# A change to a kernel

A Trainium2 kernel in raw Bass. Each change is traced through the code before it is run; then its result is given, and at the end why.

## The inputs

From the reference program:

~~~python
kernel_name = 'mk_gnn_preln_d2_gnn_r8_0325d6'
~~~

The reference program's inputs, by name, type and shape:

~~~text
x: float32 [6250, 256]
src: int32 [100000]
dst: int32 [100000]
edge_type_2: int32 [100000]
edge_weight: float32 [100000]
L0_gnn_gat_W: float32 [256, 256]
L0_gnn_att_src: float32 [4, 64]
L0_gnn_att_dst: float32 [4, 64]
L0_gnn_gat_bias: float32 [256]
L0_gnn_prelu1_a: float32 [256]
L0_gnn_Wq: float32 [256, 256]
L0_gnn_bq: float32 [256]
L0_gnn_Wk: float32 [256, 256]
L0_gnn_bk: float32 [256]
L0_gnn_Wv: float32 [256, 256]
L0_gnn_bv: float32 [256]
L0_gnn_Wskip: float32 [256, 256]
L0_gnn_bskip: float32 [256]
L0_gnn_prelu2_a: float32 [256]
L1_gnn_W_src: float32 [256, 256]
L1_gnn_W_dst: float32 [256, 256]
L1_gnn_att_src: float32 [2, 8, 32]
L1_gnn_att_dst: float32 [2, 8, 32]
L1_gnn_bias: float32 [256]
L1_gnn_ln1_g: float32 [256]
L1_gnn_ln1_b: float32 [256]
L1_gnn_ln2_g: float32 [256]
L1_gnn_ln2_b: float32 [256]
L1_gnn_ffn_W1: float32 [1024, 256]
L1_gnn_ffn_b1: float32 [1024]
L1_gnn_ffn_W2: float32 [256, 1024]
L1_gnn_ffn_b2: float32 [256]
~~~

## The kernel

This version passes the check below. Parts that the changes do not touch are left out, as marked.

~~~python
import concourse.bass as bass
from concourse import mybir
from contextlib import ExitStack
F32 = mybir.dt.float32
I32 = mybir.dt.int32
BF16 = mybir.dt.bfloat16
ALU = mybir.AluOpType
ACT = mybir.ActivationFunctionType
DVE_ENGINE = mybir.EngineType.DVE
PE_ENGINE = mybir.EngineType.PE
P = 128
N = 6250
E = 100000
D = 256
NB = (N + P - 1) // P
# ... lines 16 to 18 left out
G = 16
HALF = G // 2
VISITS = NT + NB - 1
NBATCH = (VISITS + G - 1) // G
# ... lines 23 to 27 left out
SEG = 3 * P + 1
ARENA = 10400
BIG = 1e30
DST_SCALE = 1e30
FAR = 1000.0
H0, H2, FFN = 4, 8, 1024
W0 = D + 2 * H0
W1 = D + 4
W2 = D + 4 * H2
WA = D + 2 * H2
WQ = D + 2
EPS = 1e-5
BIGW = ARENA + NB * 3 * WQ // 2
class Sems:
    def __init__(self, nc, ctx, prefix):
        self.nc, self.prefix, self.made = nc, prefix, {}
        ctx.callback(self.clear)
    def __getitem__(self, name):
        if name not in self.made:
            self.made[name] = self.nc.alloc_semaphore(f"{self.prefix}_{name}")
        return self.made[name]
    def clear(self):
        self.nc.clear_and_free_semaphores(list(self.made.values()))
        self.nc.all_engine_barrier()
class Chain:
    def __init__(self, eng, sem):
        self.eng, self.sem, self.n = eng, sem, 0
    def step(self, ins):
        self.n += 1
        ins.then_inc(self.sem, 1)
        self.eng.wait_ge(self.sem, self.n)
def wait_apart(eng, sem, value, reg):
    if isinstance(value, int):
        eng.wait_ge(sem, value)
    else:
        eng.reg_mov(reg, value)
        eng.wait_ge(sem, 1)
        eng.wait_ge(sem, reg)
def spread(ap, n):
    return ap.unsqueeze(2).to_broadcast([ap.shape[0], ap.shape[1], n])
def constants(nc, m):
    with ExitStack() as ctx:
        S = Sems(nc, ctx, "const")
        block = ctx.enter_context(nc.Block())
        @block.gpsimd
        def _(pool):
            nc.gpsimd.iota(m.iota[:, :], [[1, P]], base=0, channel_multiplier=0,
                           allow_small_or_imprecise_dtypes=True).then_inc(S["iota"], 1)
            nc.gpsimd.iota(m.pcol[:, :], [[0, 1]], base=0, channel_multiplier=1,
                           allow_small_or_imprecise_dtypes=True).then_inc(S["iota"], 1)
            nc.gpsimd.iota(m.ints[:, :], [[-G, HB]], base=0, channel_multiplier=1).then_inc(S["iota"], 1)
        @block.vector
        def _(dve):
            c = Chain(dve, S["dve"])
            nc.vector.memset(m.half[:, :], -0.5)
            nc.vector.memset(m.ones[:, :], 1.0)
            nc.vector.memset(m.ends[:, :], 0.0)
            nc.vector.memset(m.joined[:, :], 0.0)
            nc.vector.memset(m.joins[:, :, :], 0.0)
            nc.vector.memset(m.runs[:, :], -BIG)
            dve.wait_ge(S["iota"], 3)
            nc.vector.tensor_scalar(m.first_row[:, :], m.ints[:, :], 0, None, ALU.is_equal)
            c.step(nc.vector.tensor_scalar(m.ident[:, :], m.iota[:, :], m.pcol[:, 0:1], None, ALU.is_equal))
            nc.vector.tensor_copy(m.ident16[:, :], m.ident[:, :])
class Phase:
    def __init__(self, m, name, heads, table, width, summed, keys, ring):
        self.name, self.H, self.R = name, heads, heads * G
        self.table, self.W, self.WS = table, width, summed
        self.keys = keys
        self.dot = name == "attn"
        self.typed = name == "typed"
        self.ring = ring
        self.masked_at = {"gat": 2, "attn": 7, "typed": 3}[name]
        self.max_at = {"gat": 10, "attn": 13, "typed": 11}[name]
        self.X = m.big[:, 0:ring * width].rearrange("p (v w) -> p v w", w=width)
        self.tab = m.tab_of(keys)
DOT_AHEAD = 25
VISIT_END = NBATCH * G
LEAD = 2 * G
QUARTER = 4
# ... lines 108 to 113 stand in the diff
    ps = m.psum
    groups = RING // QUARTER
    SB = 3 if ph.dot else 4
    exp_banks = (3, 4, 5)
    per_bank = G if not ph.typed else G // 2
    def sum_ps(v):
        return ps[:, v % SB, 0:ph.WS]
    def expanded_at(g):
        return ps[:, 4 + g // per_bank, (g % per_bank) * 3 * K:(g % per_bank + 1) * 3 * K]
    logit_ps = ps[0:R, 6, 0:P]
    max_ps = ps[:, 6, P:P + R]
    grow_ps = ps[:, 6, 2 * P:2 * P + H]
    logit, shifted, raw = m.logit[:, 0:R], m.shifted[:, 0:R], m.raw[:, 0:R]
    def by_head(ap):
        return ap.rearrange("p (h g) -> p h g", h=H)
    def by_visit(ap):
        return ap.rearrange("p (h g) -> p g h", h=H)
    def column(k, a):
        return m.tables[:, k % TB, a * G:(a + 1) * G]
    def onehot_at(v):
        return m.onehots[:, v % 4, :] if ph.dot else m.onehots[:, v % 8, :]
    hot = 2 if ph.dot else HOT
    def onehot_t(k):
        return m.onehot_t[:, k % 2, :] if ph.dot else m.hot_ring.bitcast(BF16)[:, k % HOT, :]
    turned_onehots = ps[:, 7, 0:4 * P]
# ... lines 139 to 146 stand in the diff
        def batch_at(v):
            k, g = (v + G) // G, v % G
            return k if 0 <= k < NBATCH else None, g
        @block.sync
        def _(sp):
            def load_tables(k):
                if k >= TB:
                    if ph.dot:
                        sp.wait_ge(S["distance"], (k + 1 - TB) * G)
                    sp.wait_ge(S["dotted" if ph.dot else "scaled"], (k + 1 - TB) * G)
                sp.dma_start(m.tables[:, k % TB, :], dram.tables[k, :, :]).then_inc(S[f"tables{k % TB}"], 16)
            def load_onehots(k):
                if k >= hot:
                    if ph.dot:
                        sp.wait_ge(S["expanded"], (k - 1) * G)
                    else:
                        sp.wait_ge(S["onehots_turned"], (k + 1 - HOT) * 4)
                sp.dma_start(onehot_t(k), dram.onehot_t[k, :, :]).then_inc(S[f"onehot_t{k % hot}"], 16)
            def load_positions(k):
                if k >= 2:
                    sp.wait_ge(S["onehot_t"], k - 1)
                sp.dma_start(m.rel_row.bitcast(BF16)[:, k % 2, :], dram.rel16[k * G * P:(k + 1) * G * P].rearrange("(a n) -> a n", a=1).to_broadcast([P, G * P])).then_inc(S[f"positions{k % 2}"], 16)
            def store_onehots(k):
                sp.wait_ge(S["onehot_t"], k + 1)
                sp.dma_start(dram.onehot_t[k, :, :], onehot_t(k)).then_inc(S[f"onehot_stored{k % HOT}"], 16)
            def load_segments(k):
                if k >= 2:
                    sp.wait_ge(S["maxes"], k - 1)
                sp.dma_start(m.seg[0:R, k % 2, :], dram.segs[k * G:(k + 1) * G, :].unsqueeze(0).to_broadcast([H, G, SEG])).then_inc(S[f"segments{k % 2}"], 16)
                sp.dma_start(m.joins[0:RQ:32, k % 2, :], dram.joins[k:k + 1, :, :, :].rearrange("k a t g -> k (a t g)").to_broadcast([RQ // 32, 4 * 2 * G])).then_inc(S[f"joins{k % 2}"], 16)
            load_tables(0)
            load_tables(1)
            load_ahead = {"gat": load_positions, "attn": load_onehots, "typed": load_onehots}[ph.name]
            ahead = {"gat": 1, "attn": 0, "typed": 3}[ph.name]
            for k in range(ahead):
                load_ahead(k)
            for k in range(NBATCH):
                if k + ahead < NBATCH:
                    load_ahead(k + ahead)
                load_segments(k)
                if k + 2 < NBATCH:
                    load_tables(k + 2)
                if ph.name == "gat":
                    store_onehots(k)
            if ph.name == "gat":
                for i in range(HOT):
                    sp.wait_ge(S[f"onehot_stored{i}"], 16 * ((NBATCH - i + HOT - 1) // HOT))
        @block.gpsimd
        def _(pool):
            for v in range(VISIT_END):
                k, g = divmod(v, G)
                if g == 0:
                    pool.wait_ge(S[f"tables{k % TB}"], (k // TB + 1) * 16)
                if v >= RING:
# ... lines 201 to 206 stand in the diff
                act.wait_ge(S["shifted"], k + 1)
                if k:
                    act.wait_ge(S["rescaled"], k)
                nc.scalar.activation(m.shrink[:, 0:H], grow_ps, ACT.Exp, scale=m.first_hot[:, k:k + 1]).then_inc(S["shrink"], 1)
                if ph.dot:
                    nc.scalar.activation(m.weight[:, k % 2, 0:G], shifted, ACT.Exp).then_inc(S["weights"], 1)
                    act.wait_ge(S["weights"], k + 1)
                    nc.scalar.activation(m.neg_weight[:, k % 2, 0:G], m.weight[:, k % 2, 0:G], ACT.Copy, scale=-1.0).then_inc(S["neg"], 1)
                    act.wait_ge(S["neg"], k + 1)
                else:
                    nc.scalar.activation(rows_at(k)[:, :, D:D + H], by_visit(shifted), ACT.Exp).then_inc(S["weights"], 1)
            def distance(v):
                k, g = divmod(v, G)
                if g == 0:
                    act.wait_ge(S[f"tables{k % TB}"], (k // TB + 1) * 16)
                if v >= SB + 1:
                    act.wait_ge(S["added"], v - SB)
                nc.scalar.activation(m.dist[:, v % 4, :], m.iota[:, :], ACT.Abs, scale=-1.0,
# ... lines 225 to 231 stand in the diff
                act.wait_ge(S[f"positions{k % 2}"], (k // 2 + 1) * 16)
                at = m.rel_row.bitcast(BF16)[:, k % 2, :]
                nc.scalar.activation(at, at, ACT.Abs, scale=-1.0, bias=m.pcol[:, 0:1]).then_inc(S["spacing"], 1)
            def transposed_onehot(k):
                act.wait_ge(S["spacing"], k + 1)
                if k >= HOT:
                    act.wait_ge(S["onehots_turned"], (k + 1 - HOT) * 4)
                    act.wait_ge(S[f"onehot_stored{k % HOT}"], k // HOT * 16)
                nc.scalar.activation(onehot_t(k), m.rel_row.bitcast(BF16)[:, k % 2, :], ACT.Relu, scale=-1.0, bias=m.ones[:, 0:1]).then_inc(S["onehot_t"], 1)
            def copy_onehots(j):
                act.wait_ge(S["onehots_turned"], j + 1)
                if j >= 2:
                    act.wait_ge(S["summed"], 4 * (j - 1))
                at = j % 2 * 4
# ... lines 246 to 254 stand in the diff
                k, g = batch_at(v)
                if k is not None and g == weigh_at:
                    weigh(k)
                if ph.name == "gat" and v // G + 3 < NBATCH:
                    if v % G == 2:
                        spacing(v // G + 3)
                    if v % G == 6:
                        transposed_onehot(v // G + 3)
        @block.tensor
        def _(pe):
            def block_of(v, n):
                return nc.values_load_multi_w_load_instructions(
                    m.blocks[0:1, v:v + n], engines=[PE_ENGINE], min_val=0, max_val=NB - 1,
                    skip_runtime_bounds_check_because="visits() keeps them within the blocks")[1]
            def expand(v, blk):
                k, g = divmod(v, G)
                if g == 0:
                    if ph.name == "gat":
                        pe.wait_ge(S["onehot_t"], k + 1)
                    else:
                        pe.wait_ge(S[f"onehot_t{k % hot}"], (k // hot + 1) * 16)
                    if not ph.dot and k:
                        pe.wait_ge(S["taken"], k)
                spreading = onehot_t(k)[:, g * P:(g + 1) * P]
                if ph.dot:
                    if v >= 3:
                        pe.wait_ge(S["dotted"], v - 2)
                    for s in range(3):
                        last = nc.tensor.matmul(ps[:, exp_banks[v % 3], 0:K], spreading, ph.tab[:, bass.ds(blk, 1), s, :].rearrange("p a k -> p (a k)"),
                                                start=(s == 0), stop=(s == 2))
                    last.then_inc(S["expanded"], 1)
                    return
                last = nc.tensor.matmul(expanded_at(g), spreading, ph.tab[:, bass.ds(blk, 1), :, :].rearrange("p a s k -> p (a s k)"), start=True, stop=True)
                if g == G - 1:
                    last.then_inc(S["expanded"], 1)
            def turn_onehots(j):
                if j:
                    pe.wait_ge(S["onehots"], j)
                for i in range(4):
                    k, g = divmod(4 * j + i, G)
                    last = nc.tensor.matmul(turned_onehots[:, i * P:(i + 1) * P], onehot_t(k)[:, g * P:(g + 1) * P], m.ident16[:, :], start=True, stop=True)
                last.then_inc(S["onehots_turned"], 1)
            def turn_logits(k):
                pe.wait_ge(S["logits"], k + 1)
                if k:
                    pe.wait_ge(S["shrink"], k)
                nc.tensor.transpose(logit_ps, logit, m.ident[:, :]).then_inc(S["turned"], 1)
            def turn_max(k):
                pe.wait_ge(S["growth"], k + 1)
                nc.tensor.matmul(grow_ps, m.ones[0:R, :], m.growth[0:R, 0:H], start=True, stop=True)
                nc.tensor.transpose(max_ps, m.seg_max[0:R, :], m.ident[0:R, 0:R]).then_inc(S["max_turned"], 1)
            blks = ()
            for v in range(-2 * LEAD, VISIT_END):
                if ph.dot:
                    u = v + DOT_AHEAD + 1
                    if 0 <= u < VISIT_END:
                        if u % 4 == 0:
                            blks = block_of(u, 4)
                        expand(u, blks[u % 4])
                else:
                    k, g = (v + 2 * G) // G, v % G
                    for i in range(EXPAND_AT[g], EXPAND_AT[g + 1]) if 0 <= k < NBATCH else ():
                        if i % 4 == 0:
                            blks = block_of(k * G + i, 4)
                        expand(k * G + i, blks[i % 4])
# ... lines 320 to 326 stand in the diff
                if not ph.dot and v % 4 == 0 and 0 <= v + 4 < VISIT_END:
                    turn_onehots((v + 4) // 4)
                k, g = batch_at(v)
                if k is not None:
                    if g == ph.masked_at + 1:
                        turn_logits(k)
                    if g == ph.max_at:
                        turn_max(k)
        @block.vector
        def _(dve):
            seg_bias, first_b, last_b = (lambda k: m.seg[0:R, k % 2, 0:P + 1]), (lambda k: m.seg[0:R, k % 2, P + 1:2 * P + 1]), (lambda k: m.seg[0:R, k % 2, 2 * P + 1:SEG])
            ahead, local, with_first, seg_max = m.ahead[0:R, :], m.local[0:R, :], m.with_first[0:R, :], m.seg_max[0:R, :]
            def joins(k):
                return m.joins[0:RQ, k % 2, :].rearrange("p (a n) -> p a n", a=4)
            def blocks_of(k):
                return nc.values_load_multi_w_load_instructions(
                    m.blocks[0:1, k * G:(k + 1) * G], engines=[DVE_ENGINE], min_val=0, max_val=NB - 1,
                    skip_runtime_bounds_check_because="visits() keeps them within the blocks")[1]
            def dot(v):
                dve.wait_ge(S["expanded"], v + 1)
                if v % QUARTER == 0:
                    landed(dve, v)
                if v % G == 0 and v:
                    dve.wait_ge(S["logits"], v // G)
# ... lines 351 to 356 stand in the diff
                    landed(dve, k * G + q)
                if ph.typed:
                    parts = ps[:, 4:6, 0:8 * 3 * K].rearrange("p a (g s k) -> p a g s k", s=3, k=K)
                    both = m.both.rearrange("p (a g) k -> p a g k", a=2)
                    own = rows_at(k).rearrange("p (a g) w -> p a g w", a=2)[:, :, :, D:D + 2 * H]
                    nc.vector.tensor_tensor(both, own, parts[:, :, :, 0, :], ALU.add).then_inc(S["with_high"], 1)
                    return
                parts = ps[:, 4, 0:G * 3 * K].rearrange("p (g s k) -> p g s k", s=3, k=K)
                nc.vector.tensor_tensor(by_visit(raw), rows_at(k)[:, :, D:D + H], parts[:, :, 0, :], ALU.add).then_inc(S["with_high"], 1)
            def add_part(k, s, after, done):
                dve.wait_ge(S[after], k + 1)
                if ph.typed:
                    parts = ps[:, 4:6, 0:8 * 3 * K].rearrange("p a (g s k) -> p a g s k", s=3, k=K)
                    both = m.both.rearrange("p (a g) k -> p a g k", a=2)
                    nc.vector.tensor_tensor(both, both, parts[:, :, :, s, :], ALU.add).then_inc(S[done], 1)
                    return
                parts = ps[:, 4, 0:G * 3 * K].rearrange("p (g s k) -> p g s k", s=3, k=K)
                nc.vector.tensor_tensor(by_visit(raw), by_visit(raw), parts[:, :, s, :], ALU.add).then_inc(S[done], 1)
            def middle_part(k):
                add_part(k, 1, "with_high", "with_middle")
            def low_part(k):
                add_part(k, 2, "with_middle", "taken")
            def type_zero(k):
                dve.wait_ge(S["taken"], k + 1)
                nc.vector.tensor_copy(by_visit(raw), m.both[:, :, 0:H]).then_inc(S["type_zero"], 1)
            def type_one(k):
                dve.wait_ge(S["type_zero"], k + 1)
                nc.vector.copy_predicated(by_visit(raw), column(k, 4).bitcast(I32).unsqueeze(2).to_broadcast([P, G, H]), m.both[:, :, H:2 * H]).then_inc(S["type_one"], 1)
            def leaky(k):
                dve.wait_ge(S["type_one" if ph.typed else "taken"], k + 1)
                nc.vector.scalar_tensor_tensor(raw, raw, 0.2, raw, ALU.mult, ALU.max).then_inc(S["leaky"], 1)
            def masked(k):
                if ph.dot:
                    dve.wait_ge(S["dotted"], (k + 1) * G)
                    nc.vector.tensor_tensor(logit, raw, column(k, 2), ALU.add).then_inc(S["logits"], 1)
                else:
                    dve.wait_ge(S["leaky"], k + 1)
                    mask = column(k, 2).unsqueeze(1).to_broadcast([P, H, G])
                    nc.vector.tensor_tensor(by_head(logit), by_head(raw), mask, ALU.add).then_inc(S["logits"], 1)
            def scan_ahead(k):
                dve.wait_ge(S["turned"], k + 1)
                dve.wait_ge(S[f"segments{k % 2}"], (k // 2 + 1) * 16)
                if k:
                    dve.wait_ge(S["joined"], k)
                nc.vector.tensor_tensor_scan(ahead, seg_bias(k)[:, 0:P], logit_ps, m.joined_t[0:R, (k + 1) % 2, 64:65], ALU.add, ALU.max).then_inc(S["ahead"], 1)
            def scan_back(k):
                dve.wait_ge(S["ahead"], k + 1)
                nc.vector.tensor_tensor_scan(local[:, ::-1], seg_bias(k)[:, 1:P + 1][:, ::-1], ahead[:, ::-1], -BIG, ALU.add, ALU.max).then_inc(S["local"], 1)
            def ends(k):
                dve.wait_ge(S["local"], k + 1)
                nc.vector.tensor_copy(m.ends[0:R, 0:64].rearrange("p (a n) -> p a n", a=2)[:, :, 0:1],
                                      local[:, 0:P:P - 1].unsqueeze(2)).then_inc(S["ends"], 1)
            def turn_ends(k):
                dve.wait_ge(S["ends"], k + 1)
                nc.vector.transpose(m.ends_t[0:RQ, :], m.ends[0:RQ, :]).then_inc(S["ends_turned"], 1)
            def run_scans(k):
                dve.wait_ge(S["ends_turned"], k + 1)
                dve.wait_ge(S[f"joins{k % 2}"], (k // 2 + 1) * 16)
                nc.vector.tensor_tensor_scan(m.runs[0:RQ, 1:33], joins(k)[:, 0, :], m.ends_t[0:RQ, 32:64], -BIG, ALU.add, ALU.max).then_inc(S["runs"], 1)
                nc.vector.tensor_tensor_scan(m.runs[0:RQ, 33:65][:, ::-1], joins(k)[:, 1, :][:, ::-1], m.ends_t[0:RQ, 0:32][:, ::-1], -BIG, ALU.add, ALU.max).then_inc(S["runs"], 1)
            def from_others(k):
                dve.wait_ge(S["runs"], 2 * k + 2)
                nc.vector.tensor_tensor(m.outer[0:RQ, :].rearrange("p (a n) -> p a n", a=2),
                                        m.runs[0:RQ, 0:68].rearrange("p (a n) -> p a n", a=2)[:, :, 0:32], joins(k)[:, 2:4, :], ALU.add).then_inc(S["outer"], 1)
            def join(k):
                dve.wait_ge(S["outer"], k + 1)
                nc.vector.tensor_tensor(m.joined[0:RQ, 0:64].rearrange("p (a n) -> p a n", a=2), m.outer[0:RQ, :].rearrange("p (a n) -> p a n", a=2),
                                        m.runs[0:RQ, 1:65].rearrange("p (a n) -> p a n", a=2)[:, ::-1, :], ALU.max).then_inc(S["inner"], 1)
            def carry(k):
                dve.wait_ge(S["inner"], k + 1)
                nc.vector.tensor_copy(m.joined[0:RQ, 64:96].rearrange("p (h g) -> p h g", h=2),
                                      m.joined[0:RQ, 32:64].rearrange("p (h g) -> p h g", h=2)[:, :, G - 1:G].to_broadcast([RQ, 2, G])).then_inc(S["carry"], 1)
            def turn_joined(k):
                dve.wait_ge(S["carry"], k + 1)
                nc.vector.transpose(m.joined_t[0:RQ, k % 2, :], m.joined[0:RQ, :]).then_inc(S["joined"], 1)
            def join_first(k):
                dve.wait_ge(S["joined"], k + 1)
                nc.vector.scalar_tensor_tensor(with_first, first_b(k), m.joined_t[0:R, k % 2, 0:1], local, ALU.add, ALU.max).then_inc(S["with_first"], 1)
                nc.vector.tensor_tensor(m.grown[0:R, :], m.joined_t[0:R, (k + 1) % 2, 64:65], m.joined_t[0:R, k % 2, 0:1], ALU.subtract).then_inc(S["shrunk"], 1)
            def join_last(k):
                dve.wait_ge(S["with_first"], k + 1)
                nc.vector.scalar_tensor_tensor(seg_max, last_b(k), m.joined_t[0:R, k % 2, 32:33], with_first, ALU.add, ALU.max).then_inc(S["maxes"], 1)
                dve.wait_ge(S["shrunk"], k + 1)
                nc.vector.tensor_scalar(m.growth[0:R, 0:H], m.first_row[0:R, 0:H], m.grown[0:R, 0:1], m.cont[0:R, k:k + 1], ALU.mult, ALU.mult).then_inc(S["growth"], 1)
            def shift(k):
                dve.wait_ge(S["max_turned"], k + 1)
                if not ph.dot:
                    nc.vector.tensor_tensor(rows_at(k)[:, :, D + H:D + 2 * H], by_visit(max_ps), spread(column(k, 3), H), ALU.mult)
                nc.vector.tensor_tensor(shifted, logit, max_ps, ALU.subtract).then_inc(S["shifted"], 1)
            def edge_scale(k):
# ... lines 447 to 452 stand in the diff
                if g == 0:
                    if ph.typed:
                        dve.wait_ge(S["edge_scale"], k + 1)
                    else:
# ... lines 457 to 465 stand in the diff
                    dve.wait_ge(S["added"], k * G)
                if ph.dot:
                    row = m.acc[:, bass.ds(blk * WA, ph.WS)]
                    nc.vector.tensor_scalar(row, row, m.shrink[:, 0:1], None, ALU.mult).then_inc(S["rescaled"], 1)
                    return
                row = m.acc[:, bass.ds(blk * WA, D)].rearrange("p (h c) -> p h c", h=H)
                den = m.acc[:, bass.ds(blk * WA + D, H)]
                nc.vector.tensor_tensor(row, row, spread(m.shrink[:, 0:H], D // H), ALU.mult)
                nc.vector.tensor_tensor(den, den, m.shrink[:, 0:H], ALU.mult).then_inc(S["rescaled"], 1)
            def add(v, blk):
                dve.wait_ge(S["summed"], v + 1)
                if v % G == 0:
                    dve.wait_ge(S["rescaled"], v // G + 1)
                elif ph.dot or v >= VISIT_END - 3:
                    dve.wait_ge(S["added"], v)
                row = m.acc[:, bass.ds(blk * WA, ph.WS)]
                nc.vector.tensor_tensor(row, row, sum_ps(v), ALU.add).then_inc(S["added"], 1)
            c = ph.masked_at
            summing = {"gat": [(0, 0, source_logits), (0, 1, middle_part), (1, 0, low_part), (1, 1, leaky), (c, 0, masked)],
                       "attn": [(c - 1, 1, masked)],
                       "typed": [(0, 0, source_logits), (0, 1, middle_part), (1, 0, low_part), (1, 1, type_zero), (2, 0, type_one), (2, 1, leaky), (c, 0, masked)]}[ph.name]
            chain = [(c + 3, 0, scan_ahead), (c + 3, 0, scan_back), (c + 3, 1, ends), (c + 3, 1, turn_ends), (c + 4, 0, run_scans), (c + 4, 0, from_others),
                     (c + 4, 1, join), (c + 4, 1, carry), (c + 5, 0, turn_joined), (c + 5, 0, join_first), (c + 5, 1, join_last), (c + 7, 0, shift)]
            parts = summing + (chain if ph.dot else [
                (c + 3, 0, scan_ahead), (c + 3, 1, scan_back), (c + 4, 0, ends), (c + 4, 1, turn_ends), (c + 5, 0, run_scans), (c + 5, 1, from_others),
                (c + 6, 0, join), (c + 6, 1, carry), (c + 7, 0, turn_joined), (c + 7, 1, join_first), (c + 8, 0, join_last),
                (c + 10, 0, shift)])
            nc.vector.memset(m.acc[:, :], 0.0).then_inc(S["cleared"], 1)
            nc.vector.memset(m.joined_t[:, 1, 64:65], -BIG).then_inc(S["cleared"], 1)
            dve.wait_ge(S["cleared"], 2)
            blks = ()
            for v in range(-3 * G, VISIT_END + 1):
                if not ph.dot and 0 <= v + 2 < VISIT_END:
# ... lines 499 to 504 stand in the diff
                for at, place, part in parts:
                    if k is not None and (at, place) == (g, 0):
                        part(k)
                if 0 <= v < VISIT_END and v % G == 0:
                    last_blk, blks = (blks[G - 1] if v else None), blocks_of(v // G)
                if v >= 1:
                    add(v - 1, last_blk if v % G == 0 and v < VISIT_END else blks[(v - 1) % G])
                for at, place, part in parts:
                    if k is not None and (at, place) == (g, 1):
                        part(k)
                if v >= 0 and v % G == 0 and v < VISIT_END:
                    rescale(v // G, blks[0])
class Space:
    def __init__(self, tensor, at=0):
        self.tensor, self.at = tensor, at
    def take(self, *shape):
        n = 1
        for s in shape:
            n *= s
        ap = self.tensor[:, self.at:self.at + n]
        self.at += n
        assert self.at <= self.tensor.shape[1], self.at
        if len(shape) == 2:
            ap = ap.rearrange("p (a b) -> p a b", a=shape[0])
        if len(shape) == 3:
            ap = ap.rearrange("p (a b c) -> p a b c", a=shape[0], b=shape[1])
        return ap
U = 4
def node_blocks(eng, *stages):
    last = max(lag for lag, _ in stages)
    start = last + U
    start += (NB - start) % U
    def turn(i, r):
        for lag, stage in stages:
            b = i - lag
            if not isinstance(b, int) or 0 <= b < NB:
                stage(b, (r - lag) % U)
    for i in range(start):
        turn(i, i)
    with eng.Fori(0, (NB - start) // U) as j:
        for r in range(start, start + U):
            turn(j * U + r, r)
    for i in range(NB, NB + last):
        turn(i, i)
def landed(eng, sem, b, p):
    eng.wait_ge(sem, (b - p) * (16 // U) + 16)
def vacated(eng, sem, b, p, buffers=U):
    if not (isinstance(b, int) and b < buffers):
        eng.wait_ge(sem, (b - p) * (16 // buffers))
def all_landed(eng, S, name):
    for p in range(U):
        eng.wait_ge(S[f"{name}{p}"], 16 * ((NB - p + U - 1) // U))
def use(eng, sem, b, ahead=0):
    if isinstance(b, int):
        if b - ahead >= 0:
            eng.wait_ge(sem, b - ahead + 1)
    else:
        eng.wait_ge(sem, b + (1 - ahead))
def as_row(v, n=P):
    return v.rearrange("(a n) -> a n", a=1).to_broadcast([n, v.shape[0]])
def rows_of(t, b, width=None):
    return t[bass.ds(b * P, P), 0:(width or t.shape[1])]
def head_mask_into(nc, m, chain, mask, C, heads):
    shift = {64: 6, 32: 5}[C]
    a = m.head_int[:, 0:2 * heads].rearrange("p (c h) -> p c h", c=2)
    chain.step(nc.vector.tensor_scalar(a, a, shift, None, ALU.arith_shift_right))
    chain.step(nc.vector.tensor_scalar(mask, a, 0, None, ALU.is_equal))
def split3(c, nc, part, value, rest):
    c.step(nc.vector.tensor_copy(part(0), value))
    c.step(nc.vector.tensor_tensor(rest, value, part(0), ALU.subtract))
    c.step(nc.vector.tensor_copy(part(1), rest))
    c.step(nc.vector.tensor_tensor(part(2), rest, part(1), ALU.subtract))
def layernorm_stats(nc, dve, S, x, st, b, idle, tag="ln"):
    nc.vector.bn_stats(st[:, 0:6], x).then_inc(S[tag + "_stats"], 1)
    wait_apart(dve, S[tag + "_stats"], b + 1, idle)
    nc.vector.bn_aggr(st[:, 6:8], st[:, 0:6]).then_inc(S[tag + "_aggr"], 1)
    use(dve, S[tag + "_aggr"], b)
    nc.vector.tensor_scalar(st[:, 8:9], st[:, 7:8], EPS, None, ALU.add).then_inc(S[tag + "_var"], 1)
def inverse_root(nc, pool, S, m, st, b, tag="ln"):
    use(pool, S[tag + "_var"], b)
    nc.gpsimd.tensor_tensor(st[:, 9:10], st[:, 8:9], m.half[:, :], ALU.pow).then_inc(S[tag + "_rstd"], 1)
def visits_and_nodes_in(nc, m, args, dram):
# ... lines 587 to 589 left out
    before = [v_.take(NV // 2).bitcast(BF16) for _ in range(2)]
# ... lines 591 to 605 left out
    x, h, hT, row, st, rest = n_.take(U, D), n_.take(U, D), n_.take(2, D), n_.take(U, W0), n_.take(U, 10), n_.take(NB, H0)
# ... lines 607 to 612 left out
    with ExitStack() as ctx:
        S = Sems(nc, ctx, "first")
# ... lines 615 to 666 left out
        def _(pool):
# ... lines 668 to 671 left out
            def records(c):
                pool.indirect_dma_start(rec[c], None, dram.edges, bass.IndirectOffsetOnAxis(ap=tile_i[:, c:c + 1], axis=0)).then_inc(S[f"rec{c}"], 16)
                pool.indirect_dma_start(wrec[c], None, dram.weights, bass.IndirectOffsetOnAxis(ap=tile_i[:, c:c + 1], axis=0)).then_inc(S[f"wrec{c}"], 16)
            step = iter(range(STEPS))
            nc.gpsimd.iota(v_idx, [[P, VC]], base=0, channel_multiplier=1,
                           allow_small_or_imprecise_dtypes=True).then_inc(S["iota"], 1)
            nc.gpsimd.iota(v_row, [[1, NV]], base=0, channel_multiplier=0,
                           allow_small_or_imprecise_dtypes=True).then_inc(S["iota"], 1)
            nc.gpsimd.iota(m.head_int[:, 0:2 * H0], [[P, 2], [-64, H0]], base=0, channel_multiplier=1).then_inc(S["iota"], 1)
# ... lines 681 to 695 left out
        def _(act):
# ... lines 697 to 702 left out
            def copy_row(b):
                if 0 <= b < NB:
# ... lines 705 to 708 left out
                    nc.scalar.activation(row[:, b % U, :], ps[:, 2 + b % 2, 0:W0], ACT.Copy).then_inc(S["row"], 1)
            def store(b):
                if 0 <= b < NB:
                    act.wait_ge(S["row"], b + 1)
                    act.dma_start(dram.t0[b * P:(b + 1) * P, :], row[:, b % U, :]).then_inc(S[f"row_stored{b % U}"], 16)
# ... lines 714 to 735 left out
        def _(pe):
# ... lines 737 to 744 left out
            def project(b):
                if 0 <= b < NB:
# ... lines 747 to 749 left out
                    if b >= 2:
                        pe.wait_ge(S["row"], b - 1)
# ... lines 752 to 762 left out
            def turn_chunk(c):
                pe.wait_ge(S["chunk"], c + 1)
                pe.wait_ge(S[f"wrec{c}"], 16)
                if c == 0:
                    pe.wait_ge(S["summed"], 1)
# ... lines 768 to 804 left out
        def _(dve):
# ... lines 806 to 821 left out
            def own_logits(b):
                if 0 <= b < NB:
                    dve.wait_ge(S["row"], b + 1)
                    nc.vector.tensor_copy(m.self_logit[:, b, 0:2 * H0], row[:, b % U, D:W0]).then_inc(S["self"], 1)
# ... lines 826 to 835 left out
            dve.wait_ge(S["iota"], 3)
# ... lines 837 to 839 left out
            dve.wait_ge(S["last_dst"], 16 * sum(c * P < NT for c in range(VC)))
# ... lines 841 to 845 left out
                nc.vector.tensor_scalar(before[c % 2], v_row, v_end[:, c:c + 1], None, ALU.is_gt).then_inc(S["before"], 1)
# ... lines 847 to 864 left out
            nc.vector.tensor_copy(blk128, t_idx).then_inc(S["summed"], 1)
            c_.step(nc.vector.tensor_tensor(blk, v_idx, t_idx, ALU.subtract))
            c_.step(nc.vector.tensor_scalar(blk, blk, float(NB - 1), None, ALU.min))
            dve.wait_ge(S["summed"], 1)
# ... lines 869 to 908 left out
            nc.vector.tensor_tensor(same, first, lastd, ALU.is_equal)
            nc.vector.memset(outs, 0.0)
            nc.vector.tensor_scalar(bias0, first, prev[:, 0:1], BIG, ALU.is_equal, ALU.mult)
            c_.step(nc.vector.tensor_tensor(cont, first, prev, ALU.is_equal))
# ... lines 913 to 927 left out
            c_.step(nc.vector.tensor_scalar(m.first_hot[:, :], ps[:, 4, KB:KB + NBATCH], m.pcol[:, 0:1], None, ALU.is_equal))
def acc_rows(m, b, at, n):
    return m.acc[:, bass.ds(b * WA + at, n)]
def by_heads(ap, H):
    return ap.rearrange("p (h c) -> p h c", h=H)
def one(ap):
    return ap.rearrange("p a k -> p (a k)")
def share_tiles(sp_, H):
    return sp_.take(NB, H), sp_.take(NB, H)
# ... lines 937 to 940 left out
def head_shares(nc, m, dve, S, H, src_at, dst_at, eps, t, keep, own, meanwhile=None):
    acc = m.acc[:, :].rearrange("p (b w) -> p b w", b=NB)
    den, top = acc[:, :, D:D + H], acc[:, :, D + H:D + 2 * H]
    src, dst = m.self_logit[:, :, src_at:src_at + H], m.self_logit[:, :, dst_at:dst_at + H]
# ... lines 945 to 960 left out
    nc.vector.tensor_tensor(own, t[4], t[0], ALU.mult).then_inc(S["own_share"], 1)
# ... lines 962 to 968 left out
def nodes_mid(nc, m, args, dram, sp_):
    KW = D + 1
    keep, own = share_tiles(sp_, H0)
# ... lines 972 to 981 left out
    with ExitStack() as ctx:
        S = Sems(nc, ctx, "mid")
# ... lines 984 to 987 left out
        def _(sp):
            def load(b, p):
                use(sp, S["own"], b, U)
# ... lines 991 to 1003 left out
        def _(pool):
            def own_bias(b, p):
                use(pool, S["own"], b)
# ... lines 1007 to 1011 left out
        def _(act):
            def own_rows(b, p):
                landed(act, S[f"h{p}"], b, p)
                use(act, S["joined"], b, 2)
                for q in range(H0):
                    at = slice(q * (D // H0), (q + 1) * (D // H0))
                    last = nc.scalar.activation(t2[:, p % 2, at], h[:, p, at], ACT.Copy, scale=one(own[:, bass.ds(b, 1), q:q + 1]))
                last.then_inc(S["own"], 1)
# ... lines 1020 to 1075 left out
        def _(dve):
            def spread_bias():
                dve.wait_ge(S["bq"], 16)
                nc.vector.tensor_copy(bqs, spread(bq, P)).then_inc(S["bqs"], 1)
            def output(b, p):
                use(dve, S["x1"], b, U)
                nc.vector.tensor_tensor(by_heads(t1[:, p, :], H0), by_heads(acc_rows(m, b, 0, D), H0), spread(one(keep[:, bass.ds(b, 1), :]), D // H0), ALU.mult).then_inc(S["kept"], 1)
# ... lines 1083 to 1111 left out
            head_shares(nc, m, dve, S, H0, 0, H0, 1e-16, t, keep, own, spread_bias)
            dve.wait_ge(S["keep_share"], 1)
            node_blocks(dve, (5, low_part), (4, less_high), (3, biased), (1, activate), (0, output))
def nodes_between(nc, m, args, dram, sp_):
# ... lines 1116 to 1123 left out
    row, st = sp_.take(2, W2), sp_.take(U, 10)
# ... lines 1125 to 1127 left out
    with ExitStack() as ctx:
        S = Sems(nc, ctx, "between")
# ... lines 1130 to 1142 left out
        def _(pool):
            nc.gpsimd.iota(m.head_int[:, 0:2 * H2], [[P, 2], [-32, H2]], base=0, channel_multiplier=1).then_inc(S["iota"], 1)
# ... lines 1145 to 1151 left out
        def _(act):
# ... lines 1153 to 1175 left out
            def copy_row(b, p):
# ... lines 1177 to 1179 left out
                nc.scalar.activation(row[:, p % 2, :], ps[:, 6 + p % 2, 0:W2], ACT.Copy).then_inc(S["row"], 1)
            def store(b, p):
                use(act, S["row"], b)
                act.dma_start(rows_of(dram.t2, b), row[:, p % 2, :]).then_inc(S[f"row_stored{p % 2}"], 16)
# ... lines 1184 to 1195 left out
        def _(pe):
# ... lines 1197 to 1226 left out
            def project(b, p):
                use(pe, S["hT"], b)
                use(pe, S["row"], b, 2)
# ... lines 1230 to 1237 left out
        def _(dve):
# ... lines 1239 to 1268 left out
            def own_logits(b, p):
                use(dve, S["row"], b)
                nc.vector.tensor_copy(m.self_logit[:, bass.ds(b, 1), :], row[:, p % 2, D:W2].unsqueeze(1)).then_inc(S["self"], 1)
# ... lines 1272 to 1276 left out
            dve.wait_ge(S["iota"], 1)
# ... lines 1278 to 1286 left out
def nodes_ffn(nc, m, args, dram, sp_):
    FC = FFN // P
    keep, own = share_tiles(sp_, H2)
# ... lines 1290 to 1300 left out
    with ExitStack() as ctx:
        S = Sems(nc, ctx, "ffn")
        block = ctx.enter_context(nc.Block())
        @block.sync
        def _(sp):
            def load(b, p):
                use(sp, S["own"], b, U)
# ... lines 1308 to 1321 left out
        def _(pool):
            def own_rows(b, p):
# ... lines 1324 to 1328 left out
                nc.gpsimd.tensor_tensor(by_heads(t2[:, p % 2, :], H2), by_heads(xs[:, p, :], H2), spread(one(own[:, bass.ds(b, 1), :]), D // H2), ALU.mult).then_inc(S["own"], 1)
                use(pool, S["own"], b)
# ... lines 1331 to 1405 left out
        def _(dve):
            idle = dve.alloc_register("ffn_idle")
            def attention(b, p):
                use(dve, S["z"], b, 2)
                nc.vector.tensor_tensor(by_heads(t1[:, p % 2, :], H2), by_heads(acc_rows(m, b, 0, D), H2), spread(one(keep[:, bass.ds(b, 1), :]), D // H2), ALU.mult).then_inc(S["kept"], 1)
# ... lines 1411 to 1441 left out
            head_shares(nc, m, dve, S, H2, 0, 2 * H2, 0.0, t, keep, own)
# ... lines 1443 to 1446 left out
def build_program(nc, x, edges, weights, gat_W, att_src0, att_dst0, gat_bias, prelu1, Wq_t, bq, Wk_t, Wv, bv, Wskip, bskip, prelu2,
# ... lines 1448 to 1454 left out
    dram.edges, dram.weights = edges, weights
    with ExitStack() as ctx:
# ... lines 1457 to 1461 left out
        dram.onehot_t = dr("onehots", [NBATCH, P, G * P], BF16)
# ... lines 1463 to 1485 left out
        m.iota, m.pcol, m.ident = sb("iota", [P, P]), sb("pcol", [P, 1]), sb("ident", [P, P])
# ... lines 1487 to 1493 left out
        m.onehots = sb("onehots_or_distances", [P, 8, P])
        m.dist = m.onehots[:, 4:8, :]
# ... lines 1496 to 1501 left out
        m.both, m.edge_scale = sb("both", [P, G, 2 * HB]), sb("edge_scale", [P, G, HB])
        m.weight, m.neg_weight = sb("weight", [P, 2, G]), sb("neg_weight", [P, 2, G])
# ... lines 1504 to 1511 left out
        edge_pass(nc, m, dram, Phase(m, "typed", H2, dram.t2, W2, WA, 2 * H2, 48))
        nodes_ffn(nc, m, args, dram, Space(m.arena))
_INS = ["x", "edges", "weights", "L0_gnn_gat_W", "L0_gnn_att_src", "L0_gnn_att_dst", "L0_gnn_gat_bias", "L0_gnn_prelu1_a",
# ... lines 1515 to 1517 left out
def kernel(**inputs):
# ... lines 1519 to 1528 left out
    given["weights"] = tiled(given["edge_weight"], 0)
# ... lines 1530 to 1546 left out
~~~

## The check

Each version is built for the chip and then run in the instruction-level simulator with its race detector on. The run must end, and the outputs must be finite and agree with the reference within bounds. A version can fail by a data race, a semaphore race, a deadlock, NaN or inf, wrong values, a read of memory that it has not written, or a refusal by the build. The simulator fills memory that was never written with NaN and refuses most reads of bytes that still belong to an earlier tile.

## Change 1, to the kernel above

~~~diff
--- before.py
+++ after.py
@@ -108,6 +108,11 @@
 TB = 5
 HOT = 6
 EXPAND_AT = (0, 0, 0, 2, 3, 4, 6, 7, 8, 10, 11, 12, 14, 15, 16, 16, 16)
+LATE = VISIT_END - LEAD
+def of_other(v):
+    return v >= LATE and v % 3 > 0
+def others_until(v):
+    return sum(of_other(u) for u in range(v))
 def edge_pass(nc, m, dram, ph):
     H, R, X, K, RING = ph.H, ph.R, ph.X, ph.keys, ph.ring
     RQ = max(R, 32)
@@ -139,8 +144,17 @@
     def rows_at(k):
         at = k * G % RING
         return X[:, at:at + G, :]
+    def heads_of(v):
+        return X[:, v % RING, 0:D].rearrange("p (h c) -> p h c", h=H)
+    def row_weights(v):
+        return m.edge_scale[:, v % G, 0:H] if ph.typed else X[:, v % RING, D:D + H]
     with ExitStack() as ctx:
         S = Sems(nc, ctx, ph.name)
+        def ready(eng, own, v):
+            if of_other(v):
+                eng.wait_ge(S["other"], others_until(v + 1))
+            else:
+                eng.wait_ge(S[own], v + 1 - others_until(v))
         block = ctx.enter_context(nc.Block())
         def landed(eng, v):
             eng.wait_ge(S[f"rows{v // QUARTER % groups}"], (v // RING + 1) * QUARTER * 16)
@@ -201,6 +215,11 @@
                     pool.wait_ge(S["summed"], v - RING + 1)
                 pool.indirect_dma_start(X[:, v % RING, :], None, ph.table,
                                         bass.IndirectOffsetOnAxis(ap=column(k, 0)[:, g:g + 1].bitcast(I32), axis=0)).then_inc(S[f"rows{v // QUARTER % groups}"], 16)
+            for v in range(LATE, VISIT_END):
+                if not ph.dot and of_other(v):
+                    k, g = divmod(v, G)
+                    pool.wait_ge(S["edge_scale" if ph.typed else "weights"], k + 1)
+                    nc.gpsimd.tensor_tensor(heads_of(v), heads_of(v), spread(row_weights(v), D // H), ALU.mult).then_inc(S["other"], 1)
         @block.scalar
         def _(act):
             def weigh(k):
@@ -225,7 +244,7 @@
                                      bias=column(k, 1)[:, g:g + 1]).then_inc(S["distance"], 1)
             def onehot(v):
                 k, g = divmod(v, G)
-                act.wait_ge(S["distance"], v + 1)
+                act.wait_ge(S["distance"], v + 1 - others_until(v))
                 nc.scalar.activation(m.onehots[:, v % 4, :], m.dist[:, v % 4, :], ACT.Relu,
                                      scale=m.neg_weight[:, k % 2, g:g + 1], bias=m.weight[:, k % 2, g:g + 1]).then_inc(S["onehot"], 1)
             def spacing(k):
@@ -246,9 +265,9 @@
                 nc.scalar.activation(m.onehots[:, at:at + 4, :], turned_onehots.rearrange("p (v n) -> p v n", n=P), ACT.Copy).then_inc(S["onehots"], 1)
             weigh_at = G - 1 if ph.dot else G - 2
             for v in range(-3 * G, VISIT_END):
-                if ph.dot and 0 <= v + 1 < VISIT_END:
+                if ph.dot and 0 <= v + 1 < VISIT_END and not of_other(v + 1):
                     distance(v + 1)
-                if ph.dot and v >= 0:
+                if ph.dot and v >= 0 and not of_other(v):
                     onehot(v)
                 if not ph.dot and v % 4 == 1 and 0 <= v + 3 < VISIT_END:
                     copy_onehots((v + 3) // 4)
@@ -320,7 +339,9 @@
                 if v >= 0:
                     if not ph.dot and v % 4 == 0:
                         pe.wait_ge(S["onehots"], v // 4 + 1)
-                    pe.wait_ge(S["onehot" if ph.dot else "scaled"], v + 1)
+                    ready(pe, "onehot" if ph.dot else "scaled", v)
+                    if v >= LATE - 1:
+                        pe.wait_ge(S["added"], v + 1 - SB)
                     if ph.dot and v == VISIT_END - 1:
                         pe.wait_ge(S["added"], v + 1 - SB)
                     nc.tensor.matmul(sum_ps(v), onehot_at(v), X[:, v % RING, 0:ph.WS], start=True, stop=True).then_inc(S["summed"], 1)
@@ -351,6 +372,12 @@
                 nc.vector.tensor_tensor_reduce(out=m.junk[:, v % 3, 0:K], in0=ps[:, exp_banks[v % 3], 0:K], in1=X[:, v % RING, 0:K], scale=1.0,
                                                scalar=0.0, op0=ALU.mult, op1=ALU.add,
                                                accum_out=m.raw[:, v % G:v % G + 1]).then_inc(S["dotted"], 1)
+            def other_onehot(v):
+                k, g = divmod(v, G)
+                if g == 1 or v == LATE + 1:
+                    dve.wait_ge(S["neg"], k + 1)
+                dve.wait_ge(S["summed"], v - 3)
+                nc.vector.tensor_scalar(m.onehots[:, v % 4, :], m.iota[:, :], column(k, 1)[:, g:g + 1], m.weight[:, k % 2, g:g + 1], ALU.is_equal, ALU.mult).then_inc(S["other"], 1)
             def source_logits(k):
                 dve.wait_ge(S["expanded"], k + 1)
                 for q in range(0, G, QUARTER):
@@ -447,6 +474,8 @@
                 if not ph.typed:
                     return
                 dve.wait_ge(S["weights"], k + 1)
+                if others_until(k * G):
+                    dve.wait_ge(S["other"], others_until(k * G))
                 nc.vector.tensor_tensor(m.edge_scale[:, :, 0:H], rows_at(k)[:, :, D:D + H], spread(column(k, 5), H), ALU.mult).then_inc(S["edge_scale"], 1)
             def scale_rows(v):
                 k, g = divmod(v, G)
@@ -457,9 +486,8 @@
                         dve.wait_ge(S["weights"], k + 1)
                 if v >= 4:
                     dve.wait_ge(S["added"], v - 3)
-                row = X[:, v % RING, 0:D].rearrange("p (h c) -> p h c", h=H)
-                w = m.edge_scale[:, g, 0:H] if ph.typed else X[:, v % RING, D:D + H]
-                nc.vector.tensor_tensor(row, row, spread(w, D // H), ALU.mult).then_inc(S["scaled"], 1)
+                if not of_other(v):
+                    nc.vector.tensor_tensor(heads_of(v), heads_of(v), spread(row_weights(v), D // H), ALU.mult).then_inc(S["scaled"], 1)
             def rescale(k, blk):
                 dve.wait_ge(S["shrink"], k + 1)
                 if k:
@@ -499,6 +527,8 @@
                     if (v + 2) % G == 0:
                         edge_scale((v + 2) // G)
                     scale_rows(v + 2)
+                if ph.dot and v + 1 < VISIT_END and of_other(v + 1):
+                    other_onehot(v + 1)
                 if ph.dot and 0 <= v + DOT_AHEAD < VISIT_END:
                     dot(v + DOT_AHEAD)
                 k, g = batch_at(v)
~~~

### Trace

1. The hunks in order.
 - Constants: `LATE = VISIT_END - LEAD`, `of_other`, `others_until`.
 - Helpers: `heads_of`, `row_weights`, and `ready`, which waits on `other` or on the phase's own semaphore.
 - Pool: after its gathers, late row scaling in gat and typed, increments `other`.
 - `onehot`: the `distance` target drops by `others_until(v)`. The ACT loop skips `distance` and `onehot` for other visits.
 - PE: `ready`, plus an `added` wait from `LATE - 1` on.
 - DVE: new `other_onehot`, writing `m.onehots[:, v % 4, :]`. `edge_scale` gains an `other` wait, `scale_rows` skips other visits, and the loop calls `other_onehot(v + 1)`.

2. Numbers. `NB` = 49. The line that sets `NT` is left out; 100000 edges over 128 give 782 tiles. Then `VISITS` = 830, `NBATCH` = 52, `VISIT_END` = 832, `LATE` = 800. `of_other(v)` asks `v % 3 > 0`. 800 = 3·266 + 2, so 800 is an other visit, 801 is not, 802 and 803 are, 804 is not. In batch 51, 816 is not and 817 is. Should `NT` count one more edge per node (831), `LATE` would be 848, and 848 % 3 is also 2, so the pattern at the first late visits is the same.

3. Do the counts in `ready` match the producers? For a non-other v, the own increments up to and including v number v + 1 - others_until(v). For v = 799 that is 800. For v = 801 it is 802 - 1 = 801, and `scaled` has 800 from 0..799 plus one for 801. For v = 800, `others_until(801)` = 1. The last visit, 831 = 3·277, is not other; its target equals the total own increments. The counts agree, and `distance` in `onehot` uses the same formula.

4. Do other users of `scaled` and `distance` still get enough? `load_tables` waits for at most (51 + 1 - 5)·16 = 752, below 800, where own increments are still one per visit. These waits are all met.

5. Can Pool starve the gathers or be starved? Its new loop comes after all gathers. In typed, `RING` is 48, and gather 831 needs `summed` ≥ 784, which covers visits before `LATE`. The gat ring size is in a left-out line; any ring of 32 or more asks at most 800, which no other visit feeds. Pool then waits for `weights` or `edge_scale` 51. DVE issues `edge_scale(50)` at loop v = 798, before anything it does needs `other`. No cycle shows here.

6. Does Pool read landed rows? `source_logits(k)` runs `landed` for all four quarters before its sum; the result passes through `logits`, `shifted` and `weights` before Pool starts. Its operands are SBUF rows and SBUF weights, with no PSUM, so the engine can reach them. `shift` writes columns D+H to D+2H, and Pool writes 0 to D. In gat the weight columns are written by ACT before the `weights` increment. PE reads the row after `other`. This path closes.

7. Is `edge_scale` overwritten while Pool still reads it? `edge_scale(51)` is called at v = 814 and waits for `others_until(816)`. Of 800..815, five are multiples of three (801, 804, 807, 810, 813), so the wait is for 11. Pool finishes those 11 on `edge_scale` 51, already given. The overwrite is ordered, and there is no cycle.

8. PSUM reuse: in gat and typed PE used to inherit `added` from `scale_rows`. With other visits that link weakens, and `if v >= LATE - 1: pe.wait_ge(S["added"], v + 1 - SB)` restores it: v = 800, SB = 4 asks 797, i.e. add(796), the last user of slot 800 % 4 = 0. In attn, SB = 3 asks 798, i.e. add(797), slot 2. For `add` itself in gat, the `added` wait in `scale_rows` stays outside the new `if`, so add(v-2) is still complete before add(v-1).

9. Attn one-hot slots: `other_onehot(v)` waits `summed` ≥ v - 3, so matmul v - 4 has read slot v % 4. `m.dist` is slots 4..7 and is not touched. Table column 1 of batch 50 is not reloaded, since no batch 55 exists. The slot write is safe.

10. The remaining read in `other_onehot` is `m.weight[:, k % 2, g:g + 1]`. ACT writes it in `weigh(k)`: `nc.scalar.activation(m.weight[:, k % 2, 0:G], shifted, ACT.Exp).then_inc(S["weights"], 1)`. Does DVE wait for it? The only guard is `if g == 1 or v == LATE + 1: dve.wait_ge(S["neg"], k + 1)`. For v = 800: k = 50, g = 0, and v is not 801, so the guard is skipped. The visit that would satisfy it, 801, is not other, so `other_onehot` is never called for it. The remaining other visits of batch 50 (802, 803, 805, ...) have g ≥ 2 and skip it too. Only 817, g = 1, waits in batch 51.

11. Could another wait cover 800? ACT runs `weigh(50)` where `g == weigh_at` = 15 and (v + 16)//16 = 50, that is at v = 799, after `shifted` ≥ 51. DVE issues `shift(50)` at place (14, 0), i.e. at v = 798, then add(797), then enters v = 799, whose first act is `other_onehot(800)`. Its waits up to there are `summed` 798 and the new `summed` ≥ 797. Those matmuls (visits up to 797) read one-hots made with batch 49's weights, ahead of `weigh(50)` on ACT. The `shrink` wait in `rescale(50)` comes at v = 800, later, and precedes the weights write on ACT in any case. Nothing orders ACT's write of `m.weight[:, 0, 0:16]` before DVE's read of its column 0. The Trainium skill states that engines run in parallel and synchronise only through semaphores.

12. What does it do at run time? DVE may read batch 48's stale weight for slot 0, a finite value, or the new one. Either way the write and read are unordered on every schedule, which a race detector reports before the outputs are compared. The gat phase, which runs earlier, showed no fault.

13. Weighing: counts, PSUM reuse, Pool scaling and `edge_scale` reuse hold. The attn phase has an unordered read of `m.weight` at visit 800. Wrong values could follow from the same read but rank later. The forecast is a data race between ACT's `weight` activation and DVE's `other_onehot(800)`.

Verdict before the run: it fails with a data race (chance of passing: 5 in 100).

### Result

The version failed with a data race.

~~~text
RaceCondition: Single-core race (core 0)
WRITE(weight) without proper synchronization with prior op READ(weight) which is DVE instruction #6950, but this WRITE is only synchronized with DVE instructions through #6948.
Prior Instruction I-78087 : DVE TensorScalarPtr wait:S[attn_summed]>=797 out=[dt.float32@onehots_or_distances_set:[[1024, 128], [1, 128]]] in=[dt.float32@iota_set:[[128, 128], [1, 128]], dt.float32@tables_set+16:[[480, 128], [1, 1]], dt.float32@weight_set:[[32, 128], [1, 1]]] op0=AluOpType.is_equal reverse0=False op1=AluOpType.mult reverse1=False apply_transpose=False is_tensor_scalar_addr=False is_scalar_tensor_tensor=False is_tensor_tensor_scan=False negate_second_output=False  update:S[attn_other]++1
Current Instruction I-41557 : ACT Activation out=[dt.float32@weight_set:[[32, 128], [1, 16]]] in=[dt.float32@shifted_set:[[128, 128], [1, 16]], 0, 1, 0] func=ActivationFunctionType.Exp  update:S[attn_weights]++1
~~~

## Trying a fix

Steps 10 and 11 found this. DVE #6950, waiting only `attn_summed`>=797, is `other_onehot(800)` reading `weight`; the ACT Exp write is `weigh(50)`, ordered against DVE only through #6948. The guard naming `LATE + 1` skips 800; a repair can make each batch's first other visit wait for `neg`.

~~~diff
--- before.py
+++ after.py
@@ -375,5 +375,5 @@
             def other_onehot(v):
                 k, g = divmod(v, G)
-                if g == 1 or v == LATE + 1:
+                if g < 2:
                     dve.wait_ge(S["neg"], k + 1)
                 dve.wait_ge(S["summed"], v - 3)
~~~

Of two neighbouring visits at least one is other, so `g < 2` makes 800 wait for `neg` 51 and 817 for 52, before either reads `weight`. No cycle: `shift(50)` is issued at v = 798, ahead of the wait at v = 799, and `weigh(50)` needs nothing later from DVE. Slots and counts recount well. The remaining risk is a fault the race hid later in attn, or in typed, where Pool scaling has not yet been shown to run. Chance of passing: 88 in 100.

The patched version passed the check.

The run confirms that waiting for `neg` at 800 and 817 satisfies the check, so attn ended cleanly and Pool's late scaling in typed ran too; the patched version was not run on a chip. The patch cures the fault, since the weight meant is now read. It gives up only the freedom of DVE to run ahead of `weigh(k)` there, and keeps the whole change.

## Why change 1 failed

A read on one engine of a value that another writes must be ordered after the write's completion by a wait, direct or through other engines; being issued earlier is not enough. The rule comes from the message and from the Trainium skill's architecture page. Before the change ACT both wrote these weights and read them in `onehot`, after its own wait for `neg` in `weigh(k)`. A chip could read the stale weight as well (not run).

The trace in hindsight. The forecast was right. Step 10 decided it by finding that the guard is skipped at v = 800 and that 801 is never an other visit; step 11 showed that no earlier wait covers the read. Its list of waits leaves out `max_turned` ≥ 51 in `shift(50)` and `added` ≥ 797 in `add(797)`; neither comes after ACT's write in `weigh(50)`, so its conclusion stands. Step 2 derived `NT` from the edge count, because its line is left out, and the printed `attn_summed` target of 797 settles `LATE` = 800. Step 5 left the gat ring size open, and the patched version settles that doubt for the check only. Step 10 says that 802 and 803 skip the guard but does not follow them; their reads were unordered too, while 805 follows `add(802)`, whose `summed` ≥ 803 covers matmul 801 and so ACT's `onehot(801)`. In the patched version the wait at 800 covers 802 and 803 through DVE's program order.

To carry over. When a consumer moves to another engine and its wait is issued only for chosen indices, list the indices for which the function is really called and check that the first one in each batch meets the condition or comes after another wait that covers the write.
